# Rescheduling the attention phase and sharing the low-part weight split between Vector and GpSimd

A Trainium2 kernel in raw Bass, reviewed for correctness before it was run.

## The reference

~~~python
import numpy as np
import jax
import jax.numpy as jnp
def _softmax(x, axis=-1):
    return jax.nn.softmax(x, axis=axis)
def _gelu(x):
    return jax.nn.gelu(x, approximate=True)
def _silu(x):
    return jax.nn.silu(x)
def _sigmoid(x):
    return jax.nn.sigmoid(x)
def _layernorm(x, axis=-1, eps=1e-05):
    m = jnp.mean(x, axis=axis, keepdims=True)
    v = jnp.var(x, axis=axis, keepdims=True)
    return (x - m) / jnp.sqrt(v + eps)
def _scatter_add(tgt, idx, src, axis=0):
    return tgt.at[idx].add(src)
def _segment_sum(src, seg, n):
    return jax.ops.segment_sum(src, seg, n)
kernel_name = 'mk_flamingo_gated_d1_seqx_r4_5ab9d2'
def setup_inputs(seed: int=0):
    np.random.seed(seed)
    _w = jnp.asarray
    def _rec_inputs():
        import jax
        import jax.numpy as jnp
        _rk = jax.random.key(seed)
        x = -0.000125 + 0.9999 * jax.random.normal(jax.random.fold_in(_rk, 1), (2, 512, 1024), jnp.float32)
        _lenS = 512 - jax.random.randint(jax.random.fold_in(_rk, 7), (2,), 0, max(1, 512 // 4) + 1, jnp.int32)
        _lenS2 = 1024 - jax.random.randint(jax.random.fold_in(_rk, 8), (2,), 0, max(1, 1024 // 4) + 1, jnp.int32)
        _ctx_4096P = jax.random.normal(jax.random.fold_in(_rk, 11), (2, 16, 1024), jnp.float32)
        _ctx_4096c = jax.random.dirichlet(jax.random.fold_in(_rk, 511), 0.3 * jnp.ones((16,), jnp.float32), (2, 1024))
        _ctx_4096t = jnp.einsum('bsk,bkd->bsd', _ctx_4096c, _ctx_4096P)
        _ctx_4096t = _ctx_4096t * jax.lax.rsqrt(jnp.mean(jnp.square(_ctx_4096t)) + 1e-12) * 0.953939
        ctx_4096 = -5.72187e-05 + 0.999849 * (_ctx_4096t + 0.3 * jax.random.normal(jax.random.fold_in(_rk, 611), (2, 1024, 1024), jnp.float32))
        _g = jax.random.normal(jax.random.fold_in(_rk, 9001), (2, 1), jnp.float32)
        _g = jnp.sign(_g) * jnp.maximum(jnp.abs(_g), 1.0) + (_g == 0) * 1.0
        g_xattn = _g[0]
        g_ffn = _g[1]
        return (x, ctx_4096, g_xattn, g_ffn)
    x, ctx_4096, g_xattn, g_ffn = _rec_inputs()
    def _L0_xattn_setup():
        import jax, jax.numpy as jnp
        import numpy as np
        QMIN = 0.0
        QMAX = 255.0
        def fake_quant(x, scale, zp):
            s = scale.reshape(())
            z = zp.reshape(())
            q = jnp.clip(jnp.round(x / s + z), QMIN, QMAX)
            return (q - z) * s
        key = jax.random.key(seed)
        k1, k2 = jax.random.split(key)
        B, M, K, N = (4, 512, 1024, 1024)
        x1 = jax.random.normal(k1, (B, M, K), dtype=jnp.float32)
        x2 = jax.random.normal(k2, (B, K, N), dtype=jnp.float32)
        x1_scale = jnp.full((1,), 8.0 / 255.0, dtype=jnp.float32)
        x1_zp = jnp.full((1,), 128.0, dtype=jnp.float32)
        x2_scale = jnp.full((1,), 8.0 / 255.0, dtype=jnp.float32)
        x2_zp = jnp.full((1,), 128.0, dtype=jnp.float32)
        return {'x1': x1, 'x2': x2, 'x1_scale': x1_scale, 'x1_zp': x1_zp, 'x2_scale': x2_scale, 'x2_zp': x2_zp}
    _L0_xattn_all = _L0_xattn_setup()
    _L0_xattn_in = {k: v for k, v in _L0_xattn_all.items() if k in ('x1_scale', 'x1_zp', 'x2_scale', 'x2_zp')}
    del _L0_xattn_all
    def _L0_ffn_setup():
        import jax, jax.numpy as jnp
        import numpy as np
        def sparsemax(z):
            E = z.shape[-1]
            z_sorted = -jnp.sort(-z, axis=-1)
            z_cum = jnp.cumsum(z_sorted, axis=-1)
            k = jnp.arange(1, E + 1, dtype=z.dtype)
            support = 1.0 + k * z_sorted > z_cum
            k_z = jnp.sum(support, axis=-1, keepdims=True)
            tau_sum = jnp.take_along_axis(z_cum, k_z.astype(jnp.int32) - 1, axis=-1)
            tau = (tau_sum - 1.0) / k_z.astype(z.dtype)
            return jnp.maximum(z - tau, 0.0)
        key = jax.random.key(seed)
        ks = jax.random.split(key, 6)
        B, S, D_IN, D_OUT, E, R = (8, 512, 1024, 1024, 8, 16)
        x = jax.random.normal(ks[0], (B, S, D_IN), dtype=jnp.float32)
        W_base = jax.random.normal(ks[1], (D_OUT, D_IN), dtype=jnp.float32) * D_IN ** (-0.5)
        b_base = jax.random.normal(ks[2], (D_OUT,), dtype=jnp.float32) * 0.01
        W_router = jax.random.normal(ks[3], (E, D_IN), dtype=jnp.float32) * D_IN ** (-0.5)
        b_router = jnp.zeros((E,), dtype=jnp.float32)
        lora_A = jax.random.normal(ks[4], (E, D_IN, R), dtype=jnp.float32) * D_IN ** (-0.5)
        lora_B = jnp.zeros((E, R, D_OUT), dtype=jnp.float32)
        return {'x': x, 'W_base': W_base, 'b_base': b_base, 'W_router': W_router, 'b_router': b_router, 'lora_A': lora_A, 'lora_B': lora_B}
    _L0_ffn_all = _L0_ffn_setup()
    _L0_ffn_in = {k: v for k, v in _L0_ffn_all.items() if k in ('W_base', 'b_base', 'W_router', 'b_router', 'lora_A', 'lora_B')}
    del _L0_ffn_all
    return {'x': x, 'ctx_4096': ctx_4096, 'g_xattn': g_xattn, 'g_ffn': g_ffn, 'L0_xattn_x1_scale': _L0_xattn_in['x1_scale'], 'L0_xattn_x1_zp': _L0_xattn_in['x1_zp'], 'L0_xattn_x2_scale': _L0_xattn_in['x2_scale'], 'L0_xattn_x2_zp': _L0_xattn_in['x2_zp'], 'L0_ffn_W_base': _L0_ffn_in['W_base'], 'L0_ffn_b_base': _L0_ffn_in['b_base'], 'L0_ffn_W_router': _L0_ffn_in['W_router'], 'L0_ffn_b_router': _L0_ffn_in['b_router'], 'L0_ffn_lora_A': _L0_ffn_in['lora_A'], 'L0_ffn_lora_B': _L0_ffn_in['lora_B']}
def reference(x, ctx_4096, g_xattn, g_ffn, L0_xattn_x1_scale, L0_xattn_x1_zp, L0_xattn_x2_scale, L0_xattn_x2_zp, L0_ffn_W_base, L0_ffn_b_base, L0_ffn_W_router, L0_ffn_b_router, L0_ffn_lora_A, L0_ffn_lora_B):
    import jax
    import jax.numpy as jnp
    def _L0_xattn_ref(x1, x2, x1_scale, x1_zp, x2_scale, x2_zp):
        import jax, jax.numpy as jnp
        import numpy as np
        QMIN = 0.0
        QMAX = 255.0
        def fake_quant(x, scale, zp):
            s = scale.reshape(())
            z = zp.reshape(())
            q = jnp.clip(jnp.round(x / s + z), QMIN, QMAX)
            return (q - z) * s
        q1 = fake_quant(x1, x1_scale, x1_zp)
        q2 = fake_quant(x2, x2_scale, x2_zp)
        return jnp.matmul(q1, q2)
    def _L0_ffn_ref(x, W_base, b_base, W_router, b_router, lora_A, lora_B):
        import jax, jax.numpy as jnp
        import numpy as np
        def sparsemax(z):
            E = z.shape[-1]
            z_sorted = -jnp.sort(-z, axis=-1)
            z_cum = jnp.cumsum(z_sorted, axis=-1)
            k = jnp.arange(1, E + 1, dtype=z.dtype)
            support = 1.0 + k * z_sorted > z_cum
            k_z = jnp.sum(support, axis=-1, keepdims=True)
            tau_sum = jnp.take_along_axis(z_cum, k_z.astype(jnp.int32) - 1, axis=-1)
            tau = (tau_sum - 1.0) / k_z.astype(z.dtype)
            return jnp.maximum(z - tau, 0.0)
        base_out = jnp.einsum('bsd,od->bso', x, W_base) + b_base
        logits = jnp.einsum('bsd,ed->bse', x, W_router) + b_router
        weights = sparsemax(logits)
        h = jnp.einsum('bsd,edr->bser', x, lora_A)
        expert_out = jnp.einsum('bser,bse,ero->bso', h, weights, lora_B)
        return base_out + expert_out
    x = x + jnp.tanh(g_xattn[0]) * _L0_xattn_ref(_layernorm(x, axis=-1), ctx_4096, L0_xattn_x1_scale, L0_xattn_x1_zp, L0_xattn_x2_scale, L0_xattn_x2_zp)
    x = x + jnp.tanh(g_ffn[0]) * _L0_ffn_ref(_layernorm(x, axis=-1), L0_ffn_W_base, L0_ffn_b_base, L0_ffn_W_router, L0_ffn_b_router, L0_ffn_lora_A, L0_ffn_lora_B)
    return x
_drawn_inputs = setup_inputs
def setup_inputs(seed=0):
    import zlib
    import numpy as np
    out = dict(_drawn_inputs(seed))
    spreads = {'L0_ffn_b_router': (0.0, 0.8), 'L0_ffn_lora_B': (0.0, 0.572)}
    factors = {'L0_ffn_b_base': 64.0, 'L0_ffn_W_router': 4.44, 'L0_ffn_lora_A': 4.023}
    for name, (base, spread) in spreads.items():
        noise = np.random.default_rng([zlib.crc32(name.encode()), seed]).standard_normal(out[name].shape)
        drawn = base * np.exp(spread * noise) if base else spread * noise
        out[name] = jnp.asarray(drawn.astype(out[name].dtype))
    for name, factor in factors.items():
        out[name] = (out[name] * factor).astype(out[name].dtype)
    return out
~~~

## The kernel before

This version passed the check below.

~~~python
import concourse.bass as bass
from concourse import mybir
from contextlib import ExitStack
FP32 = mybir.dt.float32
FP32R = mybir.dt.float32r
FP16 = mybir.dt.float16
UINT8 = mybir.dt.uint8
INT32 = mybir.dt.int32
ALU = mybir.AluOpType
ACT = mybir.ActivationFunctionType
AX = mybir.AxisListType
P = 128
HALF = 512
EPS = 1e-5
MID = 128.0
N_SCALARS = 6
RING = 6
def flamingo_layer(nc, x, ctx, scalars, weights, b_base, lora_b, out):
    B, S, D = x.shape
    KC = D // P
    TILES = B * S // P
    TPB = S // P
    NH = D // HALF
    WC = weights.shape[1]
    ARW = WC - D
    ER = lora_b.shape[0]
    E = ARW - ER
    R = ER // E
    WIDE = 400
    CUTS = [0, WC - 2 * WIDE, WC - WIDE, WC]
    G = len(CUTS) - 1
    FIRST, SECOND, THIRD = range(G)
    HWT_AT = HALF - P
    assert CUTS[1] <= HWT_AT and ARW < CUTS[1]
    def group_cols(g):
        at = max(CUTS[g], ARW)
        return slice(at - ARW, CUTS[g + 1] - ARW), slice(at - CUTS[g], CUTS[g + 1] - CUTS[g])
    x_rows = x.rearrange("b (t p) d -> p (b t) d", p=P)
    out_rows = out.rearrange("b (t p) d -> p (b t) d", p=P)
    ctx_rows = ctx.rearrange("b (k p) n -> p b k n", p=P)
    w_rows = weights.rearrange("(k p) c -> p k c", p=P)
    KP = KC // 2
    items = [("ctx", b, k) for b in range(B) for k in range(KC)]
    items += [("w", g, kp) for g in (FIRST, SECOND) for kp in range(KP)]
    items += [("lb", 0, 0)] + [("w", THIRD, kp) for kp in range(KP)]
    FIRST_W = B * KC
    N_W = len(items) - FIRST_W
    BY_VECTOR = KP + 2
    with ExitStack() as stack:
        def sb(name, shape, dt):
            return stack.enter_context(nc.sbuf_tensor(name, shape, dt))
        def pb(name, shape, dt):
            return stack.enter_context(nc.psum_tensor(name, shape, dt))
        def sem(name):
            return stack.enter_context(nc.semaphore(name))
        xs = sb("xs", [P, TILES, D], FP32)
        ring = sb("ring", [P, RING, D], FP32)
        ctx_u8 = sb("ctx_u8", [P, 2, D], UINT8)
        ctxq = sb("ctxq", [P, B, KC, D], FP16)
        q_u8 = sb("q_u8", [P, 2, D], UINT8)
        q_16 = sb("q_16", [P, 2, D], FP16)
        qT = sb("qT", [P, 2, KC, P], FP16)
        col_term = sb("col_term", [P, B, D], FP32)
        w_hi = sb("w_hi", [P, KC, WC], FP32R)
        w_lo = sb("w_lo", [P, KC, WC], FP32R)
        lb_hi = sb("lb_hi", [P, D], FP32R)
        lb_lo = sb("lb_lo", [P, D], FP32R)
        xT_hi = sb("xT_hi", [P, 2, KC, P], FP32R)
        xT_lo = sb("xT_lo", [P, 2, KC, P], FP32R)
        hwT_hi = sb("hwT_hi", [P, P], FP32R)
        hwT_lo = sb("hwT_lo", [P, P], FP32R)
        late = ctxq[:, 0, :, :].rearrange("p k n -> p (k n)").bitcast(FP32)
        xn = late[:, 0:2 * D].rearrange("p (i d) -> p i d", i=2)
        bias = late[:, 2 * D:3 * D]
        hw = late[:, 3 * D:3 * D + ER]
        ident16 = sb("ident16", [P, P], FP16)
        ident32 = sb("ident32", [P, P], FP32)
        ones16 = sb("ones16", [P, P], FP16)
        sc = sb("sc", [P, N_SCALARS + E], FP32)
        cc = sb("cc", [P, 12], FP32)
        th = sb("th", [P, 2], FP32)
        inv_k = sb("inv_k", [P, E], FP32)
        ones_e = sb("ones_e", [P, E], FP32)
        rowsum = sb("rowsum", [P, TILES], FP32)
        row_term = sb("row_term", [P, TILES], FP32)
        stats = sb("stats", [P, 2, NH, 6], FP32)
        mv = sb("mv", [P, 2, 2], FP32)
        var_e = sb("var_e", [P, 1], FP32)
        rs = sb("rs", [P, 1], FP32)
        sd = sb("sd", [P, 1], FP32)
        qa = sb("qa", [P, 2], FP32)
        qm = sb("qm", [P, 2], FP32)
        stats2 = sb("stats2", [P, 2, NH, 6], FP32)
        mv2 = sb("mv2", [P, 2, 2], FP32)
        var2 = sb("var2", [P, 2], FP32)
        rs2 = sb("rs2", [P, 2], FP32)
        minus_half = sb("minus_half", [P, 2], FP32)
        lg = sb("lg", [P, E], FP32)
        lg_sorted = sb("lg_sorted", [P, E], FP32)
        cum = sb("cum", [P, E], FP32)
        cand = sb("cand", [P, E], FP32)
        tau = sb("tau", [P, 1], FP32)
        ew = sb("ew", [P, E], FP32)
        S1, Z1, S2, Z2 = (sc[:, i:i + 1] for i in range(4))
        b_router = sc[:, N_SCALARS:N_SCALARS + E]
        INV1, INV2, NZS1, C, D1, D2, CD1, CD2, NKZ1, SS = (cc[:, i:i + 1] for i in range(10))
        TX, TF = th[:, 0:1], th[:, 1:2]
        acc = [[pb(f"acc{s}{n}", [P, HALF], FP32) for n in range(G)] for s in range(2)]
        xbank = [pb(f"xbank{n}", [P, HALF], FP32) for n in range(NH)]
        qbank = acc[0][2][:, :].bitcast(FP16).rearrange("p (k c) -> p k c", c=P)
        def first_bank(t):
            bank = acc[t % 2][FIRST]
            return bank[:, 0:ER], bank[:, ER:ARW], bank[:, HWT_AT:HWT_AT + P]
        small_in = sem("small_in")
        x_in = [sem(f"x_in{t}") for t in range(TILES)]
        ring_in = [sem(f"ring_in{s}") for s in range(RING)]
        tanh_ready = sem("tanh_ready")
        consts_ready = sem("consts_ready")
        ident_zero = sem("ident_zero")
        ident_ready = sem("ident_ready")
        bias_ready = sem("bias_ready")
        vec = sem("vec")
        ctx_rounded = [sem("ctx_rounded0"), sem("ctx_rounded1")]
        ctx_ready = sem("ctx_ready")
        q_rounded = sem("q_rounded")
        q16_ready = sem("q16_ready")
        q_turned = sem("q_turned")
        qT_ready = sem("qT_ready")
        attn_half = sem("attn_half")
        added = sem("added")
        colsum_done = sem("colsum_done")
        col_ready = sem("col_ready")
        w_hi_done = sem("w_hi_done")
        w_lo_done = [sem("w_lo_done_v"), sem("w_lo_done_g")]
        moments = sem("moments")
        q_scale = sem("q_scale")
        rows_ready = sem("rows_ready")
        moments2 = sem("moments2")
        rs2_ready = sem("rs2_ready")
        gp = sem("gp")
        xn_ready = sem("xn_ready")
        biased = sem("biased")
        x_turned = sem("x_turned")
        xT_hi_done = sem("xT_hi_done")
        xT_lo_done = sem("xT_lo_done")
        first_done = sem("first_done")
        hw_ready = sem("hw_ready")
        hw_turned = sem("hw_turned")
        hwT_hi_done = sem("hwT_hi_done")
        hwT_lo_done = sem("hwT_lo_done")
        layer_part = sem("layer_part")
        stored = sem("stored")
        block = stack.enter_context(nc.Block())
        def ring_ready(eng, i):
            eng.wait_ge(ring_in[i % RING], 16 * (i // RING + 1))
        def low_ready(eng, i):
            n = i - FIRST_W + 1
            eng.wait_ge(w_lo_done[0], min(n, BY_VECTOR))
            if n > BY_VECTOR:
                eng.wait_ge(w_lo_done[1], n - BY_VECTOR)
        def ring_part(i):
            kind, g, _ = items[i]
            slot = ring[:, i % RING, :]
            if kind == "w":
                width = CUTS[g + 1] - CUTS[g]
                return slot[:, 0:2 * width].rearrange("p (k c) -> p k c", c=width)
            return slot
        def split_out(i):
            kind, g, kp = items[i]
            if kind == "lb":
                return lb_hi[:, :], lb_lo[:, :]
            at = (slice(None), slice(2 * kp, 2 * kp + 2), slice(CUTS[g], CUTS[g + 1]))
            return w_hi[at], w_lo[at]
        LB_ITEM = FIRST_W + 2 * KP
        def w_item(g, kp):
            return FIRST_W + g * KP + kp + (g == THIRD)
        X_AFTER = {2: 2, 4: 3, KC: 4, KC + 1: 5, KC + 5: 6, KC + 7: 7}
        @block.sync
        def _(sp):
            sp.dma_start(sc[:, :], scalars).then_inc(small_in, 16)
            for t in range(2):
                sp.dma_start(xs[:, t, :], x_rows[:, t, :]).then_inc(x_in[t], 16)
            for i, (kind, a, b) in enumerate(items):
                j = i - RING
                if j >= FIRST_W:
                    low_ready(sp, j)
                elif j >= 0:
                    sp.wait_ge(ctx_rounded[j // KC], j % KC + 1)
                if kind == "ctx":
                    src = ctx_rows[:, a, b, :]
                elif kind == "lb":
                    src = lora_b
                else:
                    src = w_rows[:, 2 * b:2 * b + 2, CUTS[a]:CUTS[a + 1]]
                sp.dma_start(ring_part(i), src).then_inc(ring_in[i % RING], 16)
                if i in X_AFTER:
                    t = X_AFTER[i]
                    sp.dma_start(xs[:, t, :], x_rows[:, t, :]).then_inc(x_in[t], 16)
                if i == FIRST_W + KP:
                    sp.wait_ge(attn_half, NH * TPB)
                    sp.dma_start(bias[:, :], b_base.partition_broadcast(P)).then_inc(small_in, 16)
            (c1, _), (c2, _), (c3, _) = (group_cols(g) for g in range(G))
            early, late_cols = slice(c1.start, c2.stop), c3
            for t in range(TILES):
                for cols, n in ((early, 2), (late_cols, 3)):
                    sp.wait_ge(added, NH * TILES + G * t + n)
                    sp.dma_start(out_rows[:, t, cols], xs[:, t, cols]).then_inc(stored, 16)
            sp.wait_ge(stored, 16 * TILES * 2)
        @block.gpsimd
        def _(pool):
            pool.memset(ident16[:, :], 0.0).then_inc(ident_zero, 1)
            pool.memset(ident32[:, :], 0.0).then_inc(ident_zero, 1)
            pool.memset(ones16[:, :], 1.0).then_inc(ident_ready, 1)
            pool.wait_ge(ident_zero, 2)
            for m in (ident16, ident32):
                pool.affine_select(out=m[:, :], in_=m[:, :], compare_op=ALU.not_equal, fill=1.0, base=0,
                                   pattern=[[-1, P]], channel_multiplier=1).then_inc(ident_ready, 1)
            pool.memset(minus_half[:, :], -0.5).then_inc(gp, 1)
            step = [1]
            def then_wait(ins):
                step[0] += 1
                ins.then_inc(gp, 1)
                pool.wait_ge(gp, step[0])
            def q_scales(t):
                i = slice(t % 2, t % 2 + 1)
                pool.wait_ge(moments, t + 1)
                then_wait(pool.tensor_scalar(var_e[:, :], mv[:, t % 2, 1:2], 1.0, EPS, ALU.mult, ALU.add))
                then_wait(pool.tensor_tensor(rs[:, :], var_e[:, :], minus_half[:, 0:1], ALU.pow))
                if t >= 2:
                    pool.wait_ge(q_rounded, t - 1)
                pool.tensor_scalar(qa[:, i], rs[:, :], INV1, 1.0, ALU.mult, ALU.mult)
                then_wait(pool.tensor_tensor(sd[:, :], var_e[:, :], rs[:, :], ALU.mult))
                pool.tensor_scalar(qm[:, i], sd[:, :], NZS1, mv[:, t % 2, 0:1], ALU.mult, ALU.add).then_inc(q_scale, 1)
            def ctx_to_16(b, k):
                pool.wait_ge(ctx_rounded[b], k + 1)
                pool.tensor_scalar(ctxq[:, b, k, :], ctx_u8[:, k % 2, :], 1.0, -MID, ALU.mult, ALU.add)\
                    .then_inc(ctx_ready, 1)
            def rsqrt2(t):
                i = slice(t % 2, t % 2 + 1)
                pool.wait_ge(moments2, t + 1)
                then_wait(pool.tensor_scalar(var2[:, i], mv2[:, t % 2, 1:2], 1.0, EPS, ALU.mult, ALU.add))
                pool.tensor_tensor(rs2[:, i], var2[:, i], minus_half[:, 0:1], ALU.pow).then_inc(rs2_ready, 1)
            def add_bias(t):
                pool.wait_ge(xn_ready, t + 1)
                pool.tensor_tensor(xs[:, t, :], xs[:, t, :], bias[:, :], ALU.add).then_inc(biased, 1)
            def low_part(i):
                pool.wait_ge(w_hi_done, i - FIRST_W + 1)
                hi, lo = split_out(i)
                pool.tensor_tensor(lo, ring_part(i), hi.bitcast(FP32), ALU.subtract).then_inc(w_lo_done[1], 1)
            pool.wait_ge(consts_ready, 1)
            q_scales(0)
            q_scales(1)
            for k in range(3):
                ctx_to_16(0, k)
            q_scales(2)
            for k in range(3, 5):
                ctx_to_16(0, k)
            q_scales(3)
            for k in range(5, KC):
                ctx_to_16(0, k)
            ctx_to_16(1, 0)
            q_scales(4)
            ctx_to_16(1, 1)
            q_scales(5)
            ctx_to_16(1, 2)
            rsqrt2(0)
            rsqrt2(1)
            for k in range(3, 6):
                ctx_to_16(1, k)
            q_scales(6)
            ctx_to_16(1, 6)
            q_scales(7)
            ctx_to_16(1, 7)
            for i in range(FIRST_W + BY_VECTOR, len(items)):
                low_part(i)
            pool.wait_ge(bias_ready, 1)
            for t in range(2):
                add_bias(t)
            for t in range(2, TILES):
                rsqrt2(t)
                add_bias(t)
        @block.scalar
        def _(act):
            act.wait_ge(small_in, 16)
            act.activation(th[:, :], sc[:, 4:6], ACT.Tanh).then_inc(tanh_ready, 1)
            def q_to_16(t):
                act.wait_ge(q_rounded, t + 1)
                if t >= 2:
                    act.wait_ge(q_turned, t - 1)
                act.activation(q_16[:, t % 2, :], q_u8[:, t % 2, :], ACT.Copy,
                               accum_out=rowsum[:, t:t + 1]).then_inc(q16_ready, 1)
            def q_out(t):
                act.wait_ge(q_turned, t + 1)
                if t >= 2:
                    act.wait_ge(attn_half, NH * (t - 1))
                act.activation(qT[:, t % 2, :, :], qbank[:, :, :], ACT.Copy, bias=-MID).then_inc(qT_ready, 1)
            def col_out(b):
                act.wait_ge(colsum_done, b + 1)
                for n in range(NH):
                    act.activation(col_term[:, b, n * HALF:(n + 1) * HALF], xbank[n][:, :], ACT.Copy, scale=CD1)\
                       .then_inc(col_ready, 1)
            def round_ctx(b, k):
                i = b * KC + k
                ring_ready(act, i)
                act.wait_ge(ctx_ready, i - 1)
                act.activation(ctx_u8[:, k % 2, :], ring_part(i), ACT.Identity, bias=Z2, scale=INV2)\
                   .then_inc(ctx_rounded[b], 1)
            def high_part(i):
                hi, _ = split_out(i)
                ring_ready(act, i)
                act.activation(hi, ring_part(i), ACT.Copy).then_inc(w_hi_done, 1)
            act.wait_ge(consts_ready, 1)
            for t in range(2):
                q_to_16(t)
                q_out(t)
            q_to_16(2)
            q_to_16(3)
            col_out(0)
            q_out(2)
            q_out(3)
            for k in range(3):
                round_ctx(1, k)
            q_to_16(4)
            q_out(4)
            round_ctx(1, 3)
            q_to_16(5)
            q_out(5)
            for k in range(4, KC):
                round_ctx(1, k)
            q_to_16(6)
            q_to_16(7)
            col_out(1)
            q_out(6)
            for i in range(FIRST_W, FIRST_W + 2):
                high_part(i)
            q_out(7)
            high_part(FIRST_W + 2)
            def xT_high(t):
                for n in range(NH):
                    act.wait_ge(x_turned, NH * t + n + 1)
                    act.activation(xT_hi[:, t % 2, n * 4:(n + 1) * 4, :],
                                   xbank[n][:, :].rearrange("p (k c) -> p k c", c=P), ACT.Copy)\
                       .then_inc(xT_hi_done, 1)
            def hwT_high(t):
                act.wait_ge(hw_turned, t + 1)
                act.activation(hwT_hi[:, :], first_bank(t)[2], ACT.Copy).then_inc(hwT_hi_done, 1)
            xT_high(0)
            for i in range(FIRST_W + 3, len(items)):
                high_part(i)
            for t in range(TILES):
                hwT_high(t)
                if t + 1 < TILES:
                    xT_high(t + 1)
        @block.vector
        def _(dve):
            step = [0]
            def then_wait(ins):
                step[0] += 1
                ins.then_inc(vec, 1)
                dve.wait_ge(vec, step[0])
            for e in range(E):
                dve.memset(inv_k[:, e:e + 1], 1.0 / (e + 1))
            dve.memset(ones_e[:, :], 1.0)
            dve.wait_ge(small_in, 16)
            dve.wait_ge(tanh_ready, 1)
            dve.reciprocal(INV1, S1)
            dve.reciprocal(INV2, S2)
            dve.scalar_tensor_tensor(NZS1, Z1, -1.0, S1, ALU.mult, ALU.mult)
            dve.tensor_scalar(D1, Z1, -1.0, MID, ALU.mult, ALU.add)
            dve.tensor_scalar(D2, Z2, -1.0, MID, ALU.mult, ALU.add)
            dve.tensor_scalar(NKZ1, Z1, -float(D), None, ALU.mult)
            then_wait(dve.tensor_tensor(SS, S1, S2, ALU.mult))
            then_wait(dve.tensor_tensor(C, SS, TX, ALU.mult))
            dve.tensor_tensor(CD1, C, D1, ALU.mult)
            then_wait(dve.tensor_tensor(CD2, C, D2, ALU.mult))
            dve.tensor_copy(tau[:, :], CD2).then_inc(consts_ready, 1)
            def tile_moments(t):
                dve.wait_ge(x_in[t], 16)
                if t >= 2:
                    dve.wait_ge(q_scale, t - 1)
                for n in range(NH):
                    ins = dve.bn_stats(stats[:, t % 2, n, :], xs[:, t, n * HALF:(n + 1) * HALF])
                then_wait(ins)
                dve.bn_aggr(mv[:, t % 2, :], stats[:, t % 2, :, :].rearrange("p n s -> p (n s)")).then_inc(moments, 1)
            def quantise(t):
                dve.wait_ge(q_scale, t + 1)
                if t >= 2:
                    dve.wait_ge(q16_ready, t - 1)
                dve.tensor_scalar(q_u8[:, t % 2, :], xs[:, t, :], qm[:, t % 2:t % 2 + 1], qa[:, t % 2:t % 2 + 1],
                                  ALU.subtract, ALU.mult).then_inc(q_rounded, 1)
            def round_ctx(k):
                ring_ready(dve, k)
                if k >= 2:
                    dve.wait_ge(ctx_ready, k - 1)
                dve.tensor_scalar(ctx_u8[:, k % 2, :], ring_part(k), INV2, Z2, ALU.mult, ALU.add)\
                   .then_inc(ctx_rounded[0], 1)
            def add_attention(t):
                for n in range(NH):
                    cols = slice(n * HALF, (n + 1) * HALF)
                    dve.wait_ge(attn_half, NH * t + n + 1)
                    dve.scalar_tensor_tensor(xs[:, t, cols], acc[t % 2][n][:, :], C, xs[:, t, cols],
                                             ALU.mult, ALU.add).then_inc(added, 1)
            def row_terms(b):
                ts = slice(b * TPB, (b + 1) * TPB)
                dve.wait_ge(q16_ready, (b + 1) * TPB)
                dve.tensor_scalar(row_term[:, ts], rowsum[:, ts], NKZ1, CD2, ALU.add, ALU.mult).then_inc(rows_ready, 1)
            def norm_moments(t):
                b = t // TPB
                dve.wait_ge(col_ready, NH * (b + 1))
                dve.wait_ge(rows_ready, b + 1)
                dve.wait_ge(added, NH * (t + 1))
                then_wait(dve.scalar_tensor_tensor(xs[:, t, :], xs[:, t, :], row_term[:, t:t + 1],
                                                   col_term[:, b, :], ALU.add, ALU.add))
                for n in range(NH):
                    ins = dve.bn_stats(stats2[:, t % 2, n, :], xs[:, t, n * HALF:(n + 1) * HALF])
                then_wait(ins)
                dve.bn_aggr(mv2[:, t % 2, :], stats2[:, t % 2, :, :].rearrange("p n s -> p (n s)")).then_inc(moments2, 1)
            def normalise(t):
                dve.wait_ge(rs2_ready, t + 1)
                if t >= 2:
                    dve.wait_ge(x_turned, NH * (t - 1))
                else:
                    dve.wait_ge(attn_half, NH * TPB)
                dve.tensor_scalar(xn[:, t % 2, :], xs[:, t, :], mv2[:, t % 2, 0:1], rs2[:, t % 2:t % 2 + 1],
                                  ALU.subtract, ALU.mult).then_inc(xn_ready, 1)
            def low_part(i):
                dve.wait_ge(w_hi_done, i - FIRST_W + 1)
                hi, lo = split_out(i)
                dve.tensor_tensor(lo, ring_part(i), hi.bitcast(FP32), ALU.subtract).then_inc(w_lo_done[0], 1)
            def xT_low(t):
                for n in range(NH):
                    dve.wait_ge(xT_hi_done, NH * t + n + 1)
                    dve.tensor_tensor(xT_lo[:, t % 2, n * 4:(n + 1) * 4, :],
                                      xbank[n][:, :].rearrange("p (k c) -> p k c", c=P),
                                      xT_hi[:, t % 2, n * 4:(n + 1) * 4, :].bitcast(FP32), ALU.subtract)\
                       .then_inc(xT_lo_done, 1)
            def route(t):
                h_psum, lg_psum, _ = first_bank(t)
                dve.wait_ge(first_done, t + 1)
                then_wait(dve.tensor_tensor(lg[:, :], lg_psum, b_router, ALU.add))
                then_wait(dve.max(lg_sorted[:, :], lg[:, :]))
                then_wait(dve.tensor_tensor_scan(cum[:, :], ones_e[:, :], lg_sorted[:, :], -1.0,
                                                 ALU.mult, ALU.add))
                then_wait(dve.tensor_tensor(cand[:, :], cum[:, :], inv_k[:, :], ALU.mult))
                then_wait(dve.reduce_max(tau[:, :], cand[:, :], AX.X))
                then_wait(dve.tensor_scalar(ew[:, :], lg[:, :], tau[:, 0:1], 0.0, ALU.subtract, ALU.max))
                dve.tensor_tensor(hw[:, :].rearrange("p (e r) -> p e r", r=R),
                                  h_psum.rearrange("p (e r) -> p e r", r=R),
                                  ew[:, :].unsqueeze(2).to_broadcast([P, E, R]), ALU.mult).then_inc(hw_ready, 1)
            def hwT_low(t):
                dve.wait_ge(hwT_hi_done, t + 1)
                dve.tensor_tensor(hwT_lo[:, :], first_bank(t)[2], hwT_hi[:, :].bitcast(FP32), ALU.subtract)\
                   .then_inc(hwT_lo_done, 1)
            def add_layer(t, g, nth):
                cols, at = group_cols(g)
                dve.wait_ge(layer_part, G * t + nth)
                dve.scalar_tensor_tensor(xs[:, t, cols], acc[t % 2][g][:, at], TF, xs[:, t, cols],
                                         ALU.mult, ALU.add).then_inc(added, 1)
            tile_moments(0)
            tile_moments(1)
            quantise(0)
            round_ctx(0)
            quantise(1)
            round_ctx(1)
            round_ctx(2)
            tile_moments(2)
            round_ctx(3)
            quantise(2)
            round_ctx(4)
            tile_moments(3)
            round_ctx(5)
            quantise(3)
            round_ctx(6)
            round_ctx(7)
            add_attention(0)
            add_attention(1)
            tile_moments(4)
            row_terms(0)
            add_attention(2)
            quantise(4)
            tile_moments(5)
            norm_moments(0)
            quantise(5)
            add_attention(3)
            norm_moments(1)
            normalise(0)
            normalise(1)
            tile_moments(6)
            tile_moments(7)
            quantise(6)
            quantise(7)
            row_terms(1)
            add_attention(4)
            add_attention(5)
            for i in range(FIRST_W, FIRST_W + 2):
                low_part(i)
            xT_low(0)
            for i in range(FIRST_W + 2, FIRST_W + 4):
                low_part(i)
            add_attention(6)
            for i in range(FIRST_W + 4, FIRST_W + BY_VECTOR):
                low_part(i)
            add_attention(7)
            dve.wait_ge(small_in, 32)
            dve.tensor_scalar(bias[:, :], bias[:, :], TF, None, ALU.mult).then_inc(bias_ready, 1)
            for t in range(TILES):
                route(t)
                hwT_low(t)
                if t + 2 < TILES:
                    norm_moments(t + 2)
                dve.wait_ge(biased, t + 1)
                add_layer(t, SECOND, 1)
                add_layer(t, FIRST, 2)
                if t + 1 < TILES:
                    xT_low(t + 1)
                if t + 2 < TILES:
                    normalise(t + 2)
                add_layer(t, THIRD, 3)
        @block.tensor
        def _(pe):
            pe.wait_ge(ident_ready, 3)
            def turn_q(t):
                pe.wait_ge(q16_ready, t + 1)
                if t:
                    pe.wait_ge(qT_ready, t)
                for k in range(KC):
                    ins = pe.transpose(qbank[:, k, :], q_16[:, t % 2, k * P:(k + 1) * P], ident16[:, :])
                ins.then_inc(q_turned, 1)
            def attend(t, n, k):
                return pe.matmul(acc[t % 2][n][:, :], qT[:, t % 2, k, :],
                                 ctxq[:, t // TPB, k, n * HALF:(n + 1) * HALF], start=(k == 0), stop=(k == KC - 1))
            def attend_first(b):
                t0 = b * TPB
                pe.wait_ge(qT_ready, t0 + 1)
                if b:
                    pe.wait_ge(added, NH * t0)
                    pe.wait_ge(col_ready, NH * b)
                for k in range(KC):
                    pe.wait_ge(ctx_ready, b * KC + k + 1)
                    for n in range(NH):
                        col = pe.matmul(xbank[n][:, :], ones16[:, :], ctxq[:, b, k, n * HALF:(n + 1) * HALF],
                                        start=(k == 0), stop=(k == KC - 1))
                    if k == KC - 1:
                        col.then_inc(colsum_done, 1)
                    for t in (t0, t0 + 1):
                        if k == 0 and t > t0:
                            pe.wait_ge(qT_ready, t + 1)
                        for n in range(NH):
                            ins = attend(t, n, k)
                            if k == KC - 1:
                                ins.then_inc(attn_half, 1)
            def attend_tile(t):
                pe.wait_ge(qT_ready, t + 1)
                pe.wait_ge(added, NH * (t - 1))
                for n in range(NH):
                    for k in range(KC):
                        ins = attend(t, n, k)
                    ins.then_inc(attn_half, 1)
            def turn_x(t):
                pe.wait_ge(xn_ready, t + 1)
                if t:
                    pe.wait_ge(xT_lo_done, NH * t)
                else:
                    pe.wait_ge(col_ready, NH * B)
                for k in range(KC):
                    ins = pe.transpose(xbank[k // 4][:, k % 4 * P:(k % 4 + 1) * P],
                                       xn[:, t % 2, k * P:(k + 1) * P], ident32[:, :])
                    if k % 4 == 3:
                        ins.then_inc(x_turned, 1)
            def layer(t, g, ks):
                cols = slice(CUTS[g], CUTS[g + 1])
                for k in ks:
                    if t == 0 and k % 2 == 0:
                        low_ready(pe, w_item(g, k // 2))
                    xh, xl = xT_hi[:, t % 2, k, :], xT_lo[:, t % 2, k, :]
                    for a, (l, r) in enumerate(((xl, w_hi), (xh, w_lo), (xh, w_hi))):
                        ins = pe.matmul(acc[t % 2][g][:, 0:CUTS[g + 1] - CUTS[g]], l, r[:, k, cols],
                                        start=(k == 0 and a == 0), stop=(k == KC - 1 and a == 2))
                return ins
            def experts(t, g):
                cols, at = group_cols(g)
                for l, r in ((hwT_lo, lb_hi), (hwT_hi, lb_lo), (hwT_hi, lb_hi)):
                    ins = pe.matmul(acc[t % 2][g][:, at], l[:, :], r[:, cols], start=False, stop=True,
                                    skip_group_check=True)
                ins.then_inc(layer_part, 1)
            turn_q(0)
            turn_q(1)
            attend_first(0)
            turn_q(2)
            turn_q(3)
            attend_tile(2)
            attend_tile(3)
            turn_q(4)
            turn_q(5)
            attend_first(1)
            turn_q(6)
            turn_q(7)
            turn_x(0)
            attend_tile(6)
            attend_tile(7)
            for t in range(TILES):
                if t == 0:
                    pe.wait_ge(added, NH * (TILES - 1))
                    pe.wait_ge(qT_ready, TILES)
                else:
                    pe.wait_ge(added, NH * TILES + G * (t - 1))
                pe.wait_ge(xT_lo_done, NH * (t + 1))
                layer(t, FIRST, range(KC)).then_inc(first_done, 1)
                layer(t, SECOND, range(KC - 2))
                pe.wait_ge(hw_ready, t + 1)
                pe.matmul(first_bank(t)[2], hw, ident32[:, :], is_transpose=True, start=False, stop=True,
                          skip_group_check=True).then_inc(hw_turned, 1)
                layer(t, SECOND, range(KC - 2, KC))
                pe.wait_ge(hwT_lo_done, t + 1)
                if t == 0:
                    low_ready(pe, LB_ITEM)
                experts(t, SECOND)
                experts(t, FIRST)
                if t + 1 < TILES:
                    turn_x(t + 1)
                layer(t, THIRD, range(KC))
                experts(t, THIRD)
def kernel(x, ctx_4096, g_xattn, g_ffn, L0_xattn_x1_scale, L0_xattn_x1_zp, L0_xattn_x2_scale, L0_xattn_x2_zp,
           L0_ffn_W_base, L0_ffn_b_base, L0_ffn_W_router, L0_ffn_b_router, L0_ffn_lora_A, L0_ffn_lora_B):
    import numpy as np
    import concourse.bacc as bacc
    from concourse.bass_utils import run_bass_kernel_spmd
    x = np.asarray(x)
    w_base, router = np.asarray(L0_ffn_W_base), np.asarray(L0_ffn_W_router)
    lora_a, lora_b = np.asarray(L0_ffn_lora_A), np.asarray(L0_ffn_lora_B)
    d_in = w_base.shape[1]
    scalars = np.concatenate([np.asarray(a).reshape(-1) for a in (
        L0_xattn_x1_scale, L0_xattn_x1_zp, L0_xattn_x2_scale, L0_xattn_x2_zp, g_xattn, g_ffn, L0_ffn_b_router)])
    arrays = {
        "x": x,
        "ctx": np.asarray(ctx_4096),
        "scalars": np.tile(scalars, (128, 1)),
        "weights": np.ascontiguousarray(np.concatenate(
            [lora_a.transpose(1, 0, 2).reshape(d_in, -1), router.T, w_base.T], axis=1)),
        "b_base": np.asarray(L0_ffn_b_base),
        "lora_b": np.ascontiguousarray(lora_b.reshape(-1, lora_b.shape[-1])),
    }
    nc = bacc.Bacc("TRN2", target_bir_lowering=False, num_devices=1)
    args = [nc.dram_tensor(f"in_{name}", a.shape, mybir.dt.from_np(a.dtype), kind="ExternalInput").ap()
            for name, a in arrays.items()]
    out = nc.dram_tensor("out_y", x.shape, mybir.dt.from_np(x.dtype), kind="ExternalOutput").ap()
    flamingo_layer(nc, *args, out)
    r = run_bass_kernel_spmd(nc, [{f"in_{name}": a for name, a in arrays.items()}], core_ids=[0])
    return r.results[0]["out_y"]
~~~

## The change

The change aims to shorten waits between engines without altering any arithmetic. A table, `LOW_BY`, now alternates the low-order halves of the weight split between Vector and GpSimd, and `low_ready` counts each engine's completions from that table. Column sums become their own step, `sum_columns`, so that TensorE can start them between the transposes of the quantised tiles. Tile moments, quantisation and context rounding move earlier on Vector, Scalar and GpSimd so that the second batch is prepared while the first is attended.

~~~diff
--- before.py
+++ after.py
@@ -44,9 +44,10 @@
     items += [("w", g, kp) for g in (FIRST, SECOND) for kp in range(KP)]
     items += [("lb", 0, 0)] + [("w", THIRD, kp) for kp in range(KP)]
     FIRST_W = B * KC
     N_W = len(items) - FIRST_W
-    BY_VECTOR = KP + 2
+    LOW_BY = "VVVVGVGVGVGVG"
+    assert len(LOW_BY) == N_W
     with ExitStack() as stack:
         def sb(name, shape, dt):
             return stack.enter_context(nc.sbuf_tensor(name, shape, dt))
         def pb(name, shape, dt):
@@ -153,12 +154,12 @@
         block = stack.enter_context(nc.Block())
         def ring_ready(eng, i):
             eng.wait_ge(ring_in[i % RING], 16 * (i // RING + 1))
         def low_ready(eng, i):
-            n = i - FIRST_W + 1
-            eng.wait_ge(w_lo_done[0], min(n, BY_VECTOR))
-            if n > BY_VECTOR:
-                eng.wait_ge(w_lo_done[1], n - BY_VECTOR)
+            done = LOW_BY[:i - FIRST_W + 1]
+            eng.wait_ge(w_lo_done[0], done.count("V"))
+            if "G" in done:
+                eng.wait_ge(w_lo_done[1], done.count("G"))
         def ring_part(i):
             kind, g, _ = items[i]
             slot = ring[:, i % RING, :]
             if kind == "w":
@@ -173,9 +174,9 @@
             return w_hi[at], w_lo[at]
         LB_ITEM = FIRST_W + 2 * KP
         def w_item(g, kp):
             return FIRST_W + g * KP + kp + (g == THIRD)
-        X_AFTER = {2: 2, 4: 3, KC: 4, KC + 1: 5, KC + 5: 6, KC + 7: 7}
+        X_AFTER = {2: 2, 4: 3, KC - 1: 4, KC + 1: 5, KC + 5: 6, KC + 7: 7}
         @block.sync
         def _(sp):
             sp.dma_start(sc[:, :], scalars).then_inc(small_in, 16)
             for t in range(2):
@@ -259,21 +260,22 @@
             for k in range(5, KC):
                 ctx_to_16(0, k)
             ctx_to_16(1, 0)
             q_scales(4)
-            ctx_to_16(1, 1)
+            for k in range(1, 4):
+                ctx_to_16(1, k)
             q_scales(5)
-            ctx_to_16(1, 2)
+            ctx_to_16(1, 4)
             rsqrt2(0)
+            ctx_to_16(1, 5)
             rsqrt2(1)
-            for k in range(3, 6):
-                ctx_to_16(1, k)
             q_scales(6)
             ctx_to_16(1, 6)
             q_scales(7)
             ctx_to_16(1, 7)
-            for i in range(FIRST_W + BY_VECTOR, len(items)):
-                low_part(i)
+            for i in range(FIRST_W, len(items)):
+                if LOW_BY[i - FIRST_W] == "G":
+                    low_part(i)
             pool.wait_ge(bias_ready, 1)
             for t in range(2):
                 add_bias(t)
             for t in range(2, TILES):
@@ -314,19 +316,21 @@
                 q_to_16(t)
                 q_out(t)
             q_to_16(2)
             q_to_16(3)
+            round_ctx(1, 0)
+            round_ctx(1, 1)
             col_out(0)
             q_out(2)
             q_out(3)
-            for k in range(3):
-                round_ctx(1, k)
+            round_ctx(1, 2)
             q_to_16(4)
+            round_ctx(1, 3)
             q_out(4)
-            round_ctx(1, 3)
+            round_ctx(1, 4)
             q_to_16(5)
             q_out(5)
-            for k in range(4, KC):
+            for k in range(5, KC):
                 round_ctx(1, k)
             q_to_16(6)
             q_to_16(7)
             col_out(1)
@@ -471,17 +475,17 @@
             round_ctx(5)
             quantise(3)
             round_ctx(6)
             round_ctx(7)
+            tile_moments(4)
             add_attention(0)
+            quantise(4)
             add_attention(1)
-            tile_moments(4)
+            tile_moments(5)
             row_terms(0)
+            quantise(5)
             add_attention(2)
-            quantise(4)
-            tile_moments(5)
             norm_moments(0)
-            quantise(5)
             add_attention(3)
             norm_moments(1)
             normalise(0)
             normalise(1)
@@ -497,16 +501,21 @@
             xT_low(0)
             for i in range(FIRST_W + 2, FIRST_W + 4):
                 low_part(i)
             add_attention(6)
-            for i in range(FIRST_W + 4, FIRST_W + BY_VECTOR):
-                low_part(i)
             add_attention(7)
             dve.wait_ge(small_in, 32)
             dve.tensor_scalar(bias[:, :], bias[:, :], TF, None, ALU.mult).then_inc(bias_ready, 1)
+            for i in range(FIRST_W + 4, FIRST_W + 8):
+                if LOW_BY[i - FIRST_W] == "V":
+                    low_part(i)
             for t in range(TILES):
                 route(t)
                 hwT_low(t)
+                if t == 0:
+                    for i in range(FIRST_W + 8, len(items)):
+                        if LOW_BY[i - FIRST_W] == "V":
+                            low_part(i)
                 if t + 2 < TILES:
                     norm_moments(t + 2)
                 dve.wait_ge(biased, t + 1)
                 add_layer(t, SECOND, 1)
@@ -528,24 +537,26 @@
                 ins.then_inc(q_turned, 1)
             def attend(t, n, k):
                 return pe.matmul(acc[t % 2][n][:, :], qT[:, t % 2, k, :],
                                  ctxq[:, t // TPB, k, n * HALF:(n + 1) * HALF], start=(k == 0), stop=(k == KC - 1))
-            def attend_first(b):
+            def sum_columns(b, k):
+                pe.wait_ge(ctx_ready, b * KC + k + 1)
+                if k == 0 and b:
+                    pe.wait_ge(col_ready, NH * b)
+                for n in range(NH):
+                    ins = pe.matmul(xbank[n][:, :], ones16[:, :], ctxq[:, b, k, n * HALF:(n + 1) * HALF],
+                                    start=(k == 0), stop=(k == KC - 1))
+                if k == KC - 1:
+                    ins.then_inc(colsum_done, 1)
+            def attend_first(b, summed):
                 t0 = b * TPB
-                pe.wait_ge(qT_ready, t0 + 1)
+                pe.wait_ge(qT_ready, t0 + 2)
                 if b:
                     pe.wait_ge(added, NH * t0)
-                    pe.wait_ge(col_ready, NH * b)
                 for k in range(KC):
-                    pe.wait_ge(ctx_ready, b * KC + k + 1)
-                    for n in range(NH):
-                        col = pe.matmul(xbank[n][:, :], ones16[:, :], ctxq[:, b, k, n * HALF:(n + 1) * HALF],
-                                        start=(k == 0), stop=(k == KC - 1))
-                    if k == KC - 1:
-                        col.then_inc(colsum_done, 1)
+                    if k >= summed:
+                        sum_columns(b, k)
                     for t in (t0, t0 + 1):
-                        if k == 0 and t > t0:
-                            pe.wait_ge(qT_ready, t + 1)
                         for n in range(NH):
                             ins = attend(t, n, k)
                             if k == KC - 1:
                                 ins.then_inc(attn_half, 1)
@@ -583,17 +594,20 @@
                     ins = pe.matmul(acc[t % 2][g][:, at], l[:, :], r[:, cols], start=False, stop=True,
                                     skip_group_check=True)
                 ins.then_inc(layer_part, 1)
             turn_q(0)
+            sum_columns(0, 0)
             turn_q(1)
-            attend_first(0)
+            sum_columns(0, 1)
+            attend_first(0, 2)
             turn_q(2)
             turn_q(3)
             attend_tile(2)
             attend_tile(3)
             turn_q(4)
             turn_q(5)
-            attend_first(1)
+            sum_columns(1, 0)
+            attend_first(1, 1)
             turn_q(6)
             turn_q(7)
             turn_x(0)
             attend_tile(6)
~~~

## The check

The check is the build for the chip, then a run in the instruction-level simulator with its race detector on. The run must end, and the outputs must be finite and agree with the reference within bounds. The ways it can end:

A. it passes
B. a data race: two accesses to the same memory (SBUF, PSUM or DRAM) that nothing orders, a PSUM bank conflict among them
C. a semaphore race: a wait that different increments can meet, or an increment or clear that is not ordered with a wait and can change what the wait sees
D. deadlock or hang: instructions wait on each other for ever, whether the build finds the cycle, the simulator stops, or the run times out
E. NaN or inf turns up in an output or on the way
F. wrong values: finite, but they differ from the reference by more than the check allows
G. a read of memory that was never written or still holds another tile's data, or an access out of bounds
H. the build refuses the kernel: no space, an operand or instruction that the hardware rules do not allow, or a check of the builder such as low-precision accumulation
I. the chip stops the program with an error

## The review, before the run

Sizes: KC=8, TILES=8, KP=4, RING=6 and FIRST_W=16. There are 29 items, so N_W=13, and `LOW_BY` has 13 letters.

**Weight split counts.** V holds items 16, 17, 18, 19, 21, 23, 25, 27. G holds 20, 22, 24, 26, 28.
- Vector issues 16–19 explicitly, then 21 and 23 from `range(FIRST_W + 4, FIRST_W + 8)`, then 25 and 27 after `hwT_low(0)`. Each item occurs once, in rising order.
- GpSimd's filtered loop issues the five G items in order.
- Each semaphore of `w_lo_done` has one incrementing engine, so the prefix counts in `low_ready` are exact.
- The low part waits on `w_hi_done`, so a reader of `w_hi` is also ordered behind Scalar. Ring reuse is ordered the same way.

**Deadlock around `hwT_low(0)`.** This is the place that deserves the least trust, because Vector defers 25 and 27 behind it.
- `hwT_low(0)` needs `hwT_high(0)`, which follows `high_part(28)` on Scalar.
- Item 28's DMA needs `low_ready(22)`, that is V≥5 and G≥2. Vector has issued 21 and 23 by then, and GpSimd needs only `w_hi_done` for 20 and 22.
- Item 27's DMA needs item 21, which follows `add_attention(7)` and the bias multiply. Neither waits for a later Scalar step.
- On TensorE, SECOND needs items 20–23 (V≥6, G≥2) and `LB_ITEM` needs V≥6, G≥3. Neither needs 25 or 27.
- THIRD needs V≥8, G≥5 and comes after `hwT_lo_done`. The cycle does not close.

**Attention phase, first batch.**
- `sum_columns(0,0)` needs `ctx_ready`≥1, which comes from `round_ctx(0)` after `quantise(0)`. Nothing in that chain needs `turn_q(1)`.
- `quantise(4)` needs `q_scales(4)`, behind `ctx_to_16(1,0)`. Scalar's `round_ctx(1,0)` now precedes `col_out(0)` and needs item 8's load and `ctx_ready`≥7.
- `tile_moments(4)` precedes `add_attention(0)`, so `moments`≥5 is met.

**Attention phase, second batch.**
- `quantise(5)` needs `q_scales(5)`, behind `ctx_to_16(1,3)`. That needs `round_ctx(1,3)`, after `q_to_16(4)`, which needs only `quantise(4)`.
- `normalise(0)` needs `rsqrt2(0)`, behind `ctx_to_16(1,4)`, then `q_out(4)` and `turn_q(4)`. TensorE reaches it once `added`≥4.
- `normalise(1)` needs `ctx_to_16(1,5)`, hence `q_out(5)` and `quantise(5)`, which is earlier on Vector.
- `tile_moments(6)` follows, and GpSimd asks for `moments`≥7 only after `rsqrt2(1)`.

**Buffers reused.**
- `ctx_u8`: `act.wait_ge(ctx_ready, i - 1)` proves the slot's item i-2 was converted. GpSimd's `ctx_to_16` order stays monotone.
- `mv`, `qa` and `qm`: guarded by `q_scale`≥t-1 and `q_rounded`≥t-1, both unchanged.
- `q_u8`, `q_16` and `qT`: guards unchanged and still keyed by t.
- `late`, over `ctxq[:, 0]`: its writers wait `attn_half`≥8. All first-batch column sums precede the final attention matmuls on TensorE.

**PSUM.**
- `xbank` stays open across `turn_q(1)`, which writes `qbank` in `acc[0][2]`, a different bank. The Trainium skill's PSUM page says `first_mm` clears only the bank it writes, so the column sum survives.
- `sum_columns(1,0)` waits `col_ready`≥2 before overwriting `xbank`.
- `acc` reuse still waits `added`≥8 for the second batch and `NH * (t - 1)` for single tiles.
- `attend_first(b, summed)` skips `ctx_ready` for k<summed, but TensorE already waited for those blocks in `sum_columns`. The stricter `qT_ready`≥t0+2 covers both tiles.

**Other checks.**
- `X_AFTER` keys are 2, 4, 7, 9, 13 and 15: distinct, each x tile loaded once.
- Operand forms, shapes and dtypes already occurred on the same engines. `lora_b` stays on GpSimd.
- The subtractions and matmul accumulation order are unchanged, so numerics do not move.

Chances: A 93%, B 2%, C 1%, D 2.5%, E 0.2%, F 0.5%, G 0.3%, H 0.4%, I 0.1%.
Forecast: A

## The result

The version passed the check.

## Which parts matter

Each of these was run through the same check:

- the change without its part at lines 177 to 269 (from `X_AFTER = {2: 2, 4: 3, KC: 4, KC + 1: 5, KC + 5: 6, KC + 7: 7}`) of the kernel before: passed the check
- the change without its part at lines 532 to 595 (from `def attend_first(b):`) of the kernel before: passed the check

## Why

**What the runs decide.** The whole change passed. It also passed with the part at lines 177 to 269 left out, so the old `X_AFTER` and the old GpSimd order of `ctx_to_16`, `q_scales` and `rsqrt2` work with the new Scalar, Vector and TensorE orders. It passed again with the whole TensorE part left out. Neither part is therefore needed for the rest to hold. The `LOW_BY` split, the Scalar order and the Vector order were never left out alone. For these, the whole run and the code are the evidence.

**Low parts deferred on Vector.** Vector issues `hwT_low(t)` for t = 0 and only then items 25 and 27. `hwT_low(0)` waits for Scalar's `hwT_high(0)`, which stands after `high_part(28)`. With `RING = 6`, item 28's load waits for `low_ready(sp, 22)`. The first seven letters of `LOW_BY` give five V and two G, that is items 16 to 19 and 21 on Vector, 20 and 22 on GpSimd. The loop `range(FIRST_W + 4, FIRST_W + 8)` issues 21 before `route(0)`, so the cycle stays open.

A small slip would close it. With 21 and 23 deferred as well, item 27's load would wait for 21. `high_part(27)` would then hold Scalar, `hwT_high(0)` would never run, and Vector would stay at `hwT_low(0)` with 21 behind it (not run).

**Counts per engine.** `w_lo_done[0]` is raised only by Vector and `w_lo_done[1]` only by GpSimd, each in rising item order. `done.count("V")` and `done.count("G")` over a prefix thus mean that every item up to `i` is done. An item out of order on one engine would let the same count stand for another set of items.

**The second batch's preparation.** On Vector, `quantise(4)` now stands between `add_attention(0)` and `add_attention(1)`. It waits for `q_scales(4)`, which on GpSimd stands behind `ctx_to_16(1, 0)`. That waits for Scalar's `round_ctx(1, 0)`, which stands before `q_to_16(4)`, the step that waits for `quantise(4)`. Had `q_scales(4)` been put behind `ctx_to_16(1, 3)`, GpSimd would wait for `round_ctx(1, 3)`. That stands behind `q_to_16(4)`, which waits for `quantise(4)`, which waits for `q_scales(4)`: a deadlock (not run). `q_scales(5)` may stand behind `ctx_to_16(1, 3)` because `round_ctx(1, 3)` precedes `q_to_16(5)`.

**Column sums.** Before the first batch, `sum_columns` runs for k = 0 and 1 and `attend_first(0, 2)` skips exactly those. Before the second it runs for k = 0 and `attend_first(1, 1)` skips that one. Each block is added once, with `start=(k == 0)`. A call of `attend_first(0, 1)` would add block 1 twice and give wrong column sums (not run). With the inputs shown `Z1` is 128, so `D1` and `CD1` are 0 and `col_term` is 0 whatever the finite sum is: the output comparison would not see this slip, and the pass says nothing of the values of the sums.

The sum stays open over `turn_q(1)`, which writes `acc[0][2]`, another bank than `xbank`. The wait `pe.wait_ge(col_ready, NH * b)` moved into `sum_columns` with the first write it protects.

**The overlay on `ctxq`.** `normalise` for t < 2 and the load of `bias` still wait for `attn_half` of 8. Column sums of the first batch come before the last of those matmuls on TensorE, so moving them earlier keeps them covered.

**Not settled.** No timing is shown, so nothing says whether the new order is faster.

## On a chip

A pass in the simulator says nothing of the speed on a chip: by the Trainium skill's page on SBUF, a Vector instruction with two SBUF inputs and a GpSimd instruction that reads SBUF contend for a shared port pair, so that the one that starts second waits for the first, and the alternating low parts are such a pair. Whether the split of `LOW_BY` gains time there is not shown by any run.

## The review in hindsight

The forecast was right. The deciding step was the trace around `hwT_low(0)`: "Item 28's DMA needs `low_ready(22)`, that is V≥5 and G≥2", followed by finding 21 and 23 issued before that point. It turned a suspicion about order into counts.

One step was thinner than it reads. For `quantise(5)` the review says of `q_to_16(4)` that it "needs only `quantise(4)`". The code also has `act.wait_ge(q_turned, t - 1)`, here 3, and Scalar must first pass `col_out(0)`, `q_out(2)`, `q_out(3)` and `round_ctx(1, 2)`. These depend on TensorE work up to `turn_q(3)`, the matmuls of `attend_first(0, 2)` and context blocks already under way, none of which waits for `quantise(5)`. The conclusion stands, but the full list belonged in the argument.

## What to carry to other kernels

When work is moved between in-order engines, list for each moved step everything that stands before it on its own engine as well as its explicit waits, and follow that list until it ends in steps already issued. With a ring of loads, include the release of the slot: a deferred reader can hold a load several items later. When one counter is split over two engines, check that each semaphore has one incrementing engine whose items are issued and complete in order, which DMAs in flight do not, so that a count over a prefix names one set of items.
